# A change to a kernel

A Trainium2 kernel in raw Bass. Each change is traced through the code before it is run; then its result is given, and at the end why.

## The inputs

The reference program's inputs, by name, type and shape:

~~~text
x: float32 [3125, 96]
src: int32 [100000]
dst: int32 [100000]
L0_gnn_qW: float32 [96, 96]
L0_gnn_kW: float32 [96, 96]
L0_gnn_vW: float32 [96, 96]
L1_gnn_W: float32 [3, 96, 96]
L1_gnn_att_src: float32 [3, 4, 24]
L1_gnn_att_dst: float32 [3, 4, 24]
L1_gnn_bias: float32 [3, 96]
~~~

## The kernel

This version passes the check below. Parts that the changes do not touch are left out, as marked.

~~~python
from contextlib import ExitStack
import concourse.bass as bass
from concourse import mybir
F32 = mybir.dt.float32
BF16 = mybir.dt.bfloat16
I32 = mybir.dt.int32
U32 = mybir.dt.uint32
U16 = mybir.dt.uint16
ALU = mybir.AluOpType
ACT = mybir.ActivationFunctionType
AX_X = mybir.AxisListType.X
RMAX = bass.bass_isa.ReduceOp.max
P = 128
HEADS = 4
HS = 32
PLANES = 4
RING = 5
BIG = 1.0e30
LAYERS = 3
SPREAD = 60.0
COUNT = 256.0
OWN = 7
POOLED = 2
E_LO = 4.5399929762484854e-05
E_HI = 22026.465794806718
def build(nc, x, src, dst, q_w, k_w, v_w, gat_w, att_src, att_dst, gat_b, out):
    N, D = x.shape
    E = src.shape[0]
    DH = D // HEADS
    NB = -(-N // P)
    NR = NB * P
    FB = 5
    FC = FB * P
    NFC = NB // FB
    CH = 448
    NCH = -(-N // CH)
    NC = NCH * CH
    TAIL = N - (NB - 1) * P
    EP = 125
    ET = E // EP
    GROUPS = ET // PLANES
    CELLS = NR * NR
    HC = HEADS * HS + 2 * HEADS
    STEPS = NB // FB * NB
    AW = 400
    NA = NR // AW
    UR = 10
    ZN = CELLS // P // NR
    assert EP * ET == E and GROUPS * PLANES == ET and NB % RING == 0 and CELLS + EP < 2 ** 24
    with ExitStack() as ctx:
        def sb(name, shape, dt, span=ctx):
            return span.enter_context(nc.sbuf_tensor(name, shape, dt))
        def stage():
            return ExitStack()
        def psum(name, shape):
            return ctx.enter_context(nc.psum_tensor(name, shape, F32))
        def sem(name):
            return ctx.enter_context(nc.semaphore(name))
        plane = [nc.dram_tensor(f"plane{i}", (CELLS + P, 1), U16).ap() for i in range(PLANES)]
        plane_v = [a[0:CELLS, :].rearrange("(b p f) o -> b p (f o)", p=P, f=NR) for a in plane]
        counts = nc.dram_tensor("counts", (NR, NR), F32).ap()
        parts_q = nc.dram_tensor("parts_q", (P, 2, HEADS, NR), BF16).ap()
        parts_k = nc.dram_tensor("parts_k", (P, 2, HEADS, NR), BF16).ap()
        ROWS_Q, ROWS_K = ((0, 0, 1, 1), (0, 2, 1, 2)), ((0, 1, 0, 1), (2, 0, 2, 1))
        counts16 = nc.dram_tensor("counts16", (NR, NR), BF16).ap()
        ident = sb("ident", [P, P], F32)
        ident16 = sb("ident16", [P, P], BF16)
        den_sel = sb("den_sel", [P, P], F32)
        ones = sb("ones", [P, P], F32)
        zero16 = sb("zero16", [P, 512], BF16)
        featT = sb("featT", [P, NR], F32)
        x1 = sb("x1", [P, NB, P], F32)[:]
        outT = sb("outT", [P, NR], F32)
        total = outT[:, 0:NB * HEADS * (DH + 1)].rearrange("p (b h f) -> p b h f", h=HEADS, f=DH + 1)
        v_sb = sb("v_sb", [P, NB, P], F32)
        h_sb = v_sb
        square = outT[:, 0:NB * D].rearrange("p (b f) -> p b f", f=D)
        w_gat = sb("w_gat", [P, P], F32)
        w_gatT = sb("w_gatT", [P, P], F32)
        att_blk = sb("att_blk", [P, 2 * HEADS], F32)
        bias = sb("bias", [P, 1], F32)
# ... lines 82 to 87 left out
        step_max = sb("step_max", [P, RING], F32)
# ... lines 89 to 92 left out
        minus10 = sb("minus10", [P, 1], F32)
        plus10 = sb("plus10", [P, 1], F32)
# ... lines 95 to 114 left out
            addend = sb("addend", [EP, 4, PLANES], U16, span)
            piece = sb("piece", [P, 2, 3, NR], BF16, span)
            rest = sb("rest", [P, 2, AW], F32, span)
        with stage() as span:
            pl_in = sb("pl_in", [P, RING, PLANES, FC], U16, span)
            k_in = sb("k_in", [P, RING, 2, HEADS, P], BF16, span)
            q_in = sb("q_in", [P, 2, HEADS, FC], BF16, span)
            cnt = sb("cnt", [P, RING, FC], F32, span)
            cnt16 = sb("cnt16", [P, RING, FC], BF16, span)
            cntT = sb("cntT", [P, FB, RING * P], BF16, span)
            wts = sb("wts", [P, UR, FC], F32, span)
        early.close()
        with stage() as span:
# ... lines 128 to 159 left out
        psU = [acc[:, 0:2, 0:FC // 2], acc[:, 2:4, 0:FC // 2]]
        psW = acc[:, 4]
        psT = acc[:, 5].bitcast(BF16)
        G4 = [(m, g, min(4, NB - g)) for m, g in enumerate(range(0, NB, 4))]
        G3 = [(m, g, min(3, NB - g)) for m, g in enumerate(range(0, NB, 3))]
        LPREP = 2 + 2 * len(G3)
        MAXOPS = 1 + NB * (1 + HEADS)
# ... lines 167 to 180 left out
        s_plane = [sem(f"s_plane{i}") for i in range(RING)]
        s_kv = [sem(f"s_kv{i}") for i in range(RING)]
        s_pair = sem("s_pair")
        s_cnt = sem("s_cnt")
        s_qc = sem("s_qc")
        s_qk = sem("s_qk")
        s_exp = sem("s_exp")
        s_clip = sem("s_clip")
        s_w = sem("s_w")
        s_pv = sem("s_pv")
        s_tr = sem("s_tr")
        s_trev = sem("s_trev")
        s_store = sem("s_store")
        s_rsum, s_rpl, s_rop, s_rtr, s_rev, s_rst = (sem(n) for n in ("s_rsum", "s_rpl", "s_rop", "s_rtr", "s_rev", "s_rst"))
        s_proj = sem("s_proj")
        s_first = sem("s_first")
# ... lines 197 to 200 left out
        s_read = sem("s_read")
        s_c16 = sem("s_c16")
        s_tot = sem("s_tot")
# ... lines 204 to 256 left out
        def heads(ap):
            return ap.rearrange("p (h c) -> p h c", h=HEADS)
        def stand(eng):
            eng.sem_inc(s_stand, 1)
        def one(ap):
            return ap.rearrange("p b f -> p (b f)")
        block = ctx.enter_context(nc.Block())
        @block.sync
        def _(sp):
# ... lines 266 to 280 left out
                        for h in range(HEADS):
                            sp.dma_start(dest[g * HS:(g + 1) * HS, k, h, :], piece[h * HS:(h + 1) * HS, t, rows_of[k][g], :]
                                         ).then_inc(s_parts, 16)
            sp.wait_ge(s_parts, 16 * 64)
            for i in range(PLANES):
                sp.wait_ge(s_scat[i], 16 * GROUPS)
            with sp.Fori(0, NFC) as c:
                sp.wait_ge(s_qk, HEADS * (NB * c + RING))
                sp.dma_start(q_in[:].rearrange("p k h f -> p (k h) f"),
                             parts_q.rearrange("p k h n -> p (k h) n")[:, :, bass.ds(c * FC, FC)]).then_inc(s_qc, 16)
                with sp.Fori(0, NB // RING) as i:
                    for j in range(RING):
                        n = c * NB + i * RING + j
                        blk = i * RING + j
                        sp.wait_ge(s_qk, HEADS * (n + 1))
                        sp.dma_start(k_in[:, j].rearrange("p k h f -> p (k h) f"),
                                     parts_k.rearrange("p k h n -> p (k h) n")[:, :, bass.ds(blk * P, P)]).then_inc(s_kv[j], 16)
                        sp.wait_ge(s_cnt, n + 1)
                        for q in range(PLANES):
                            sp.dma_start(pl_in[:, j, q, :],
                                         plane_v[q][bass.ds(blk, 1), :, bass.ds(c * FC, FC)].rearrange("b p f -> p (b f)")
                                         ).then_inc(s_plane[j], 16)
            sp.wait_ge(s_store, 16 * (STEPS // RING) + 16)
            with sp.Fori(0, LAYERS) as l:
                sp.wait_ge(s_b2e, len(G4))
# ... lines 306 to 334 left out
                    def load(c, blk, j):
                        sp.dma_start(c_in[:, j, :], counts_v[bass.ds(blk, 1), :, bass.ds(c * CH, CH)]
                                     .rearrange("b p f -> p (b f)")).then_inc(s_c[j], 16)
                        sp.dma_start(h_in[:, j, :], one(h_sb[:, bass.ds(blk, 1), :])).then_inc(s_c[j], 16)
                        sp.dma_start(as_in[:, j, :], one(logit[:, bass.ds(blk, 1), 0:HEADS])).then_inc(s_c[j], 16)
# ... lines 340 to 368 left out
        def _(pool):
# ... lines 370 to 378 left out
            nc.gpsimd.affine_select(out=ident16[:], in_=ones[:], compare_op=ALU.is_equal, fill=0.0, base=0,
                                    pattern=[[-1, P]], channel_multiplier=1).then_inc(s_pool0, 1)
            nc.gpsimd.iota(dump_i[:], [[0, 1]], base=CELLS, channel_multiplier=1).then_inc(s_pool0, 1)
            pool.sem_inc(s_amax, 1)
            pool.sem_inc(s_comb, 1)
            pool.sem_inc(s_landed, 3)
            pool.wait_ge(s_zero, 16 * ZN * PLANES)
            def scatter(g, u):
                pool.wait_ge(s_cell, g + 2)
                if True:
                    for q in range(PLANES):
                        if not isinstance(g, int) or g > 0:
                            pool.wait_ge(s_scat[q], 16 * g)
                        stand(pool)
                        nc.gpsimd.indirect_dma_start(plane[q], bass.IndirectOffsetOnAxis(cell[:, u, q:q + 1], 0),
                                                     addend[:, u, q:q + 1], None, compute_op=ALU.add
                                                     ).then_inc(s_scat[q], 16)
                    pool.sem_inc(s_landed, 1)
            for u in range(4):
                scatter(u, u)
            with pool.Fori(1, GROUPS // 4) as i:
                for u in range(4):
                    scatter(i * 4 + u, u)
            with pool.Fori(0, STEPS // RING) as i:
                for j in range(RING):
                    n = i * RING + j
                    pool.wait_ge(s_cnt, n + 1 + RING)
                    stand(pool)
                    nc.gpsimd.tensor_copy(cnt16[:, j, :], cnt[:, j, :]).then_inc(s_c16, 1)
                    for h in range(POOLED):
                        pool.wait_ge(s_exp, n * HEADS + h + 1)
                        stand(pool)
                        w = wts[:, (j * HEADS + h) % UR, :]
                        nc.gpsimd.tensor_scalar(w, w, E_HI, E_LO, ALU.min, ALU.max).then_inc(s_clip, 1)
            with pool.Fori(0, LAYERS) as l:
                pool.wait_ge(s_ext, l + 1)
                stand(pool)
                nc.gpsimd.partition_all_reduce(extremes[:], extreme[:], P, RMAX).then_inc(s_ar, 1)
                pool.wait_ge(s_route, l + 1)
                stand(pool)
# ... lines 419 to 421 left out
                with pool.If(general == 1):
                    with pool.Fori(0, NCH) as c:
                        pool.wait_ge(s_rm, (g * NCH + c + 1) * MAXOPS)
                        stand(pool)
                        nc.gpsimd.partition_all_reduce(all_max, run_max, P, RMAX).then_inc(s_amax, 1)
                with pool.Else():
                    with pool.Fori(0, NFC) as c:
                        t = f * NFC + c
                        pool.wait_ge(s_fsum, (t + 1) * FB + 1)
                        def after(k):
                            pool.wait_ge(s_comb, 4 * t + k + 1)
                            stand(pool)
                        W = DH + 1
                        s4 = sums[:, :, 0:HEADS * 4 * W].rearrange("p d (h f) -> p d h f", h=HEADS)
                        both = s4[:, :, :, 0:2 * W]
                        stand(pool)
                        nc.gpsimd.tensor_tensor(both, both, s4[:, :, :, 2 * W:4 * W], ALU.add).then_inc(s_comb, 1)
                        after(1)
                        low = s4[:, :, :, W:2 * W]
# ... lines 441 to 451 left out
        def _(pe):
# ... lines 453 to 461 left out
            def bank(m):
                if m >= 2:
                    pe.wait_ge(s_pe, m - 1)
                return psP[:, m % 2, :]
# ... lines 466 to 479 left out
            for t in range(2):
                with pe.Fori(0, NA // 4) as i:
                    for u in range(4):
                        pe.wait_ge(s_rest, t * NA + i * 4 + u + 1)
                        nc.tensor.matmul(psS[:, u, 0:AW], w_pad[0:D, t, :], featT[0:D, bass.ds((i * 4 + u) * AW, AW)],
                                         start=True, stop=True).then_inc(s_proj, 1)
            with pe.Fori(0, GROUPS // 2) as i:
                for u in range(2):
                    pe.wait_ge(s_diag, i * 2 + u + 1)
                    pe.wait_ge(s_cell, i * 2 + u + 1)
                    nc.tensor.matmul(psD[0:EP, 0:PLANES * EP], ones[0:EP, 0:EP], diag[:, u, :],
                                     start=True, stop=True).then_inc(s_keyrow, 1)
            def scores(n, j, h, k):
                if h == 0:
                    pe.wait_ge(s_kv[j], 16 * (k + 1))
                pe.wait_ge(s_read, HEADS * n + h + 1)
                for half in range(2):
                    for t in range(2):
                        last = nc.tensor.matmul(psU[h % 2][:, half, :], k_in[:, j, t, h, :],
                                                q_in[:, t, h, half * (FC // 2):(half + 1) * (FC // 2)],
                                                start=(t == 0), stop=(t == 1))
                last.then_inc(s_qk, 1)
            def transposes(n, j):
                pe.wait_ge(s_c16, n + 1)
                pe.wait_ge(s_trev, n + 1)
                for d in range(FB):
                    last = nc.tensor.transpose(psT[:, d * P:(d + 1) * P], cnt16[:, j, d * P:(d + 1) * P], ident16[:])
                last.then_inc(s_tr, 1)
            def sums(n, blk, j, h):
                pe.wait_ge(s_w, HEADS * n + h + 1)
                for d in range(FB):
                    at = (d * HEADS + h) * (DH + 1)
                    last = nc.tensor.matmul(psW[:, at:at + DH + 1], wts[:, (j * HEADS + h) % UR, d * P:(d + 1) * P],
                                            v_sb[:, bass.ds(blk, 1), HS * h:HS * h + DH + 1].rearrange("p b f -> p (b f)"),
                                            start=False, stop=False, skip_group_check=True)
                last.then_inc(s_pv, 1)
            def clear_sums():
                nc.tensor.matmul(psO[:, 0:CH], zero16[:, 0:P], zero16[:, 0:CH],
                                 start=True, stop=False, skip_group_check=True)
            def spread_den():
                nc.tensor.matmul(psD[:, 0:CH], den_sel[:], num[:], start=True, stop=True).then_inc(s_den, 1)
            with pe.Fori(0, NFC) as c:
                k0 = c * (NB // RING)
                pe.wait_ge(s_tot, c + 1)
                pe.wait_ge(s_qc, 16 * (c + 1))
                nc.tensor.matmul(psW[:, 0:500], zero16[:, 0:P], zero16[:, 0:500], start=True, stop=False, skip_group_check=True)
                for h in range(HEADS):
                    scores(c * NB, 0, h, k0)
                with pe.Fori(0, NB // RING - 1) as i:
                    for j in range(RING):
                        n = c * NB + i * RING + j
                        for h in range(HEADS):
                            scores(n + 1, (j + 1) % RING, h, k0 + i + (j + 1) // RING)
                            if h == 0:
                                transposes(n, j)
                            sums(n, i * RING + j, j, h)
                for j in range(RING):
                    n = c * NB + NB - RING + j
                    for h in range(HEADS):
                        if j + 1 < RING:
                            scores(n + 1, j + 1, h, k0 + NB // RING - 1)
                        if h == 0:
                            transposes(n, j)
                        sums(n, NB - RING + j, j, h)
            pe.wait_ge(s_x1, 1)
            for m, g, k in G4:
                if m >= 2:
                    pe.wait_ge(s_b2e, m - 1)
                for b in range(k):
                    last = nc.tensor.transpose(psP[:, m % 2, b * P:(b + 1) * P], x1[:, g + b, :], ident[:])
                last.then_inc(s_b2, 1)
            pe.wait_ge(s_b2e, len(G4))
            with pe.Fori(0, LAYERS) as l:
# ... lines 553 to 555 left out
                pe.wait_ge(s_lpe, l * LPREP + 1)
                nc.tensor.matmul(psP[:, 1, 0:2 * HEADS], w_gatT[:], att_blk[:], start=True, stop=True).then_inc(s_lp, 1)
                pe.wait_ge(s_lpe, l * LPREP + 2)
                for m, g, k in G3:
# ... lines 560 to 571 left out
                with pe.If(general == 1):
                    with pe.Fori(0, NFC) as c:
                        with pe.Fori(0, NB) as b:
                            m = g * STEPS + c * NB + b
                            pe.wait_ge(s_rsum, m + 2)
                            pe.wait_ge(s_rev, m + 1)
                            for d in range(FB):
# ... lines 579 to 601 left out
                with pe.Else():
# ... lines 603 to 611 left out
                    W = DH + 1
# ... lines 613 to 648 left out
                    pe.wait_ge(s_fe, m - 1)
                for b in range(k):
                    last = nc.tensor.transpose(psP[:, m % 2, b * P:(b + 1) * P], featT[:, (g + b) * P:(g + b + 1) * P], ident[:])
                last.then_inc(s_f, 1)
        @block.scalar
        def _(act):
            act.sem_inc(s_read, 2)
            act.sem_inc(s_trev, 1)
            act.sem_inc(s_adre, HEADS)
            act.sem_inc(s_fsum, 1)
            act.sem_inc(s_store, 16)
            act.sem_inc(s_rev, 1)
            act.sem_inc(s_rst, 16)
            act.wait_ge(s_init, 1)
            m = 0
            for _, g, k in G4:
                act.wait_ge(s_pm, m + 1)
                nc.scalar.copy(featT[0:D, g * P:(g + k) * P], psP[0:D, m % 2, 0:k * P]).then_inc(s_pe, 1)
                m += 1
            for _, g, k in G4:
# ... lines 669 to 672 left out
            for t in range(2):
                with act.Fori(0, NA // 4) as i:
                    for u in range(4):
                        at = bass.ds((i * 4 + u) * AW, AW)
                        m = t * NA + i * 4 + u
                        act.wait_ge(s_proj, m + 1)
                        nc.scalar.copy(piece[:, t, 0, at], psS[:, u, 0:AW]).then_inc(s_first, 1)
                        act.wait_ge(s_rest, m + 5)
                        nc.scalar.copy(piece[:, t, 1, at], rest[:, u % 2, :]).then_inc(s_second, 1)
            rows16 = counts16.rearrange("(c d p) n -> c p d n", d=FB, p=P)
            with act.Fori(0, NFC) as c:
                with act.Fori(0, NB // RING) as i:
                    for j in range(RING):
                        n = c * NB + i * RING + j
                        for h in range(HEADS):
                            w = wts[:, (j * HEADS + h) % UR, :]
                            wv = w.rearrange("p (k f) -> p k f", k=2)
                            act.wait_ge(s_pv, HEADS * n + h + 1)
                            act.wait_ge(s_qk, HEADS * (n + RING) + h + 1)
                            if h < POOLED:
                                nc.scalar.activation(wv, psU[h % 2], ACT.Exp).then_inc(s_exp, 1)
                                act.wait_ge(s_exp, HEADS * n + h + 1)
                                act.sem_inc(s_read, 1)
                            else:
                                nc.scalar.activation(wv, psU[h % 2], ACT.Relu, bias=plus10[:]).then_inc(s_read, 1)
                                act.wait_ge(s_read, HEADS * n + h + 3)
                                nc.scalar.activation(w, w, ACT.Exp, bias=minus10[:]).then_inc(s_exp, 1)
                        act.wait_ge(s_tr, n + 1 + RING)
                        if j == 0:
                            act.wait_ge(s_store, 16 * (c * (NB // RING) + i + 1))
                        nc.scalar.copy(cntT[:, :, j * P:(j + 1) * P], psT[:, 0:FC].rearrange("p (d f) -> p d f", d=FB)).then_inc(s_trev, 1)
                    act.wait_ge(s_trev, (c * (NB // RING) + i + 1) * RING + 1)
                    act.dma_start(rows16[bass.ds(c, 1), :, :, bass.ds(i * RING * P, RING * P)].rearrange("c p d n -> p (c d) n"),
                                  cntT[:]).then_inc(s_store, 16)
            act.wait_ge(s_var, 1)
            nc.scalar.activation(stat[:, 2, :], stat[:, 1, :], ACT.Sqrt, bias=eps[:], scale=1.0 / D).then_inc(s_std, 1)
            for m, g, k in G4:
                act.wait_ge(s_b2, m + 1)
                nc.scalar.copy(featT[:, g * P:(g + k) * P], psP[:, m % 2, 0:k * P]).then_inc(s_b2e, 1)
            with act.Fori(0, LAYERS) as l:
                act.wait_ge(s_lp, l * (2 + len(G3)) + 1)
                nc.scalar.copy(w_gatT[:], psP[:, 0, 0:P]).then_inc(s_lpe, 1)
                act.wait_ge(s_lw, (l + 1) * 16 * (4 * HEADS + 1))
                nc.scalar.copy(w_cat[:, 0:P], w_gat[:])
                act.wait_ge(s_lp, l * (2 + len(G3)) + 2)
                nc.scalar.copy(w_cat[:, P:HC], psP[:, 1, 0:2 * HEADS]).then_inc(s_lpe, 1)
                for m, g, k in G3:
                    act.wait_ge(s_lp, l * (2 + len(G3)) + 3 + m)
                    ps = psP[:, m % 2, 0:k * HC].rearrange("p (b f) -> p b f", b=k)
                    nc.scalar.copy(h_sb[:, g:g + k, :].rearrange("p b (h c) -> p b h c", h=HEADS)[:, :, :, 0:DH],
                                   ps[:, :, 0:P].rearrange("p b (h c) -> p b h c", h=HEADS)[:, :, :, 0:DH]).then_inc(s_lpe, 1)
                    nc.scalar.copy(logit[:, g:g + k, :], ps[:, :, P:HC]).then_inc(s_lpe, 1)
                act.wait_ge(s_route, l + 1)
                stand(act)
# ... lines 727 to 729 left out
                with act.If(general == 1):
                    rows32 = counts.rearrange("(c d p) n -> c p d n", d=FB, p=P)
                    with act.Fori(0, NFC) as c:
                        with act.Fori(0, NB) as b:
# ... lines 734 to 736 left out
                            nc.scalar.copy(r_out[:, 0:512], acc[:, 0, :])
                            nc.scalar.copy(r_out[:, 512:FC], acc[:, 1, 0:FC - 512]).then_inc(s_rev, 1)
                            act.wait_ge(s_rev, m + 2)
                            act.dma_start(rows32[bass.ds(c, 1), :, :, bass.ds(b * P, P)].rearrange("c p d n -> p (c d) n"),
# ... lines 741 to 756 left out
                with act.Else():
# ... lines 758 to 761 left out
                    act.wait_ge(s_sc, 2 * f + 2)
                    nc.scalar.activation(scale_d[:], scale_d[:], ACT.Exp).then_inc(s_sce, 1)
                    for k in range(2):
                        for half in range(2):
                            act.wait_ge(s_term, 4 * f + 2 * k + half + 1)
                            a = slice(half * NB * HEADS // 2, (half + 1) * NB * HEADS // 2)
                            nc.scalar.copy(parts[:, a, k, :], terms[:, a, :]).then_inc(s_part, 1)
                    with act.Fori(0, NR // AW) as i:
                        for h in range(HEADS):
                            act.wait_ge(s_adr, (f * (NR // AW) + i) * HEADS + h + 1)
                            nc.scalar.copy(ad_row[:, h, bass.ds(i * AW, AW)], psS[:, h, 0:AW]).then_inc(s_adre, 1)
                    with act.Fori(0, NFC) as c:
                        t = f * NFC + c
                        act.wait_ge(s_head, HEADS * (t + 1) * NB + HEADS * RING)
                        act.wait_ge(s_comb, 4 * t + 1)
                        for d in range(FB):
                            nc.scalar.copy(sums[:, d, :], acc[:, d, 0:500]).then_inc(s_fsum, 1)
                    for m, gg, k in G4:
                        act.wait_ge(s_xt, f * len(G4) + m + 1)
                        nc.scalar.copy(featT[:, gg * P:(gg + k) * P], psP[:, m % 2, 0:k * P]).then_inc(s_xte, 1)
            act.wait_ge(s_var, 2)
            nc.scalar.activation(stat[:, 2, :], stat[:, 1, :], ACT.Sqrt, bias=eps[:], scale=1.0 / D).then_inc(s_std, 1)
        @block.vector
        def _(dve):
            steps = [0]
            def link(ins):
                steps[0] += 1
                ins.then_inc(s_chain, 1)
                dve.wait_ge(s_chain, steps[0])
            dve.sem_inc(s_cnt, RING)
            dve.sem_inc(s_rest, 4)
            for s in (s_tot, s_rsum):
                dve.sem_inc(s, 1)
            for s in (s_num, s_layer, s_cell):
                dve.sem_inc(s, 1)
            nc.vector.memset(x_sb[:], 0.0)
            nc.vector.memset(w_pad[:], 0.0)
            nc.vector.memset(w_gat[:], 0.0)
            nc.vector.memset(att_blk[:], 0.0)
# ... lines 801 to 826 left out
            NDUP = 5
            with dve.Fori(0, GROUPS // 4) as i:
                for u in range(4):
                    g = i * 4 + u
                    def after(k):
                        dve.wait_ge(s_dup, g * NDUP + k)
                    kq = bass.ds(g * PLANES, PLANES)
                    dve.wait_ge(s_landed, g + 1)
                    nc.vector.tensor_tensor(diag[:, u % 2, :].rearrange("p (q e) -> p q e", q=PLANES),
                                            ident[0:EP, 0:EP].unsqueeze(1).to_broadcast([EP, PLANES, EP]),
                                            key[:, kq].unsqueeze(2).to_broadcast([EP, PLANES, EP]), ALU.mult).then_inc(s_diag, 1)
                    dve.wait_ge(s_keyrow, g + 1)
                    nc.vector.tensor_tensor(same[:].rearrange("p (q e) -> p q e", q=PLANES),
# ... lines 840 to 842 left out
                    nc.vector.tensor_tensor(earlier[:].rearrange("p (q e) -> p q e", q=PLANES),
                                            same[:].rearrange("p (q e) -> p q e", q=PLANES),
                                            lower[:].unsqueeze(1).to_broadcast([EP, PLANES, EP]), ALU.mult).then_inc(s_dup, 1)
                    after(2)
                    nc.vector.tensor_reduce(n_earlier[:], earlier[:].rearrange("p (q e) -> p q e", q=PLANES), AX_X, ALU.add
                                            ).then_inc(s_dup, 1)
                    after(3)
                    nc.vector.scalar_tensor_tensor(kfirst[:], n_earlier[:], 0.0, keyd[:, kq], ALU.is_equal, ALU.mult).then_inc(s_dup, 1)
                    with nc.allow_low_precision("whole numbers up to 125"):
                        nc.vector.tensor_reduce(addend[:, u, :], same[:].rearrange("p (q e) -> p q e", q=PLANES), AX_X,
                                                ALU.add).then_inc(s_dup, 1)
                    after(5)
                    nc.vector.tensor_scalar(cell[:, u, :], kfirst[:], dump[:, 0:1], None, ALU.add).then_inc(s_cell, 1)
            dve.wait_ge(s_pe, len(G4))
            link(nc.vector.tensor_tensor(x_sb[:], x_sb[:], x_sb[:], ALU.add))
            def epilogue(c_now, floor, pv_done, num, den):
                dve.wait_ge(*pv_done)
                nc.vector.tensor_copy(num[:], psO[:, 0:CH]).then_inc(s_num, 1)
                dve.wait_ge(s_den, c_now + 1)
                nc.vector.tensor_scalar(den[:], psD[:, 0:CH], floor, None, ALU.add).then_inc(s_ep, 1)
                dve.wait_ge(s_ep, c_now * 3 + 1)
                nc.vector.reciprocal(den[:], den[:]).then_inc(s_ep, 1)
                dve.wait_ge(s_ep, c_now * 3 + 2)
            with dve.Fori(0, NFC) as c:
                with dve.Fori(0, NB // RING) as i:
                    for j in range(RING):
                        n = c * NB + i * RING + j
                        dve.wait_ge(s_plane[j], 16 * PLANES * (c * (NB // RING) + i + 1))
                        for q in (0, 2):
                            nc.vector.tensor_tensor(pl_in[:, j, q, :], pl_in[:, j, q, :], pl_in[:, j, q + 1, :], ALU.add
                                                    ).then_inc(s_pair, 1)
                        dve.wait_ge(s_pair, 2 * (n + 1))
                        dve.wait_ge(s_tr, n + 1)
                        stand(dve)
                        nc.vector.tensor_tensor_reduce(cnt[:, j, :], pl_in[:, j, 0, :], pl_in[:, j, 2, :], 1.0,
                                                       step_max[:, j:j + 1], ALU.add, ALU.max, step_max[:, j:j + 1]).then_inc(s_cnt, 1)
                        dve.wait_ge(s_cnt, n + 1 + RING)
                        for h in range(HEADS):
                            if h < POOLED:
                                dve.wait_ge(s_clip, POOLED * n + h + 1)
                            else:
                                dve.wait_ge(s_exp, HEADS * n + h + 1)
                            w = wts[:, (j * HEADS + h) % UR, :]
                            nc.vector.scalar_tensor_tensor(w, w, E_HI, cnt[:, j, :], ALU.min, ALU.mult).then_inc(s_w, 1)
                dve.wait_ge(s_pv, HEADS * NB * (c + 1) + UR)
                nc.vector.tensor_copy(total[:, bass.ds(c * FB, FB), :, :],
                                      psW[:, 0:500].rearrange("p (d h f) -> p d h f", d=FB, h=HEADS)).then_inc(s_tot, 1)
            dve.wait_ge(s_tot, NFC + 1)
            link(nc.vector.tensor_scalar(rden[:], total[:, :, :, DH:DH + 1].rearrange("p b h o -> p b (h o)"), 1e-8, None, ALU.add))
            link(nc.vector.reciprocal(rden[:], rden[:]))
            link(nc.vector.tensor_tensor(total[:, :, :, 0:DH], total[:, :, :, 0:DH],
                                         rden[:].unsqueeze(3).to_broadcast([P, NB, HEADS, DH]), ALU.mult))
            x_heads = x_sb[:].rearrange("p b (h c) -> p b h c", h=HEADS)
            link(nc.vector.tensor_tensor(x_heads, x_heads, total[:, :, :, 0:DH], ALU.add))
            def layernorm(n, x_sb):
                link(nc.vector.tensor_reduce(stat[:, 0, :], x_sb, AX_X, ALU.add))
                link(nc.vector.tensor_scalar(stat[:, 0, :], stat[:, 0, :], 1.0 / D, None, ALU.mult))
                link(nc.vector.tensor_tensor(x_sb, x_sb, stat[:, 0, :].unsqueeze(2).to_broadcast([P, NB, D]), ALU.subtract))
                link(nc.vector.tensor_tensor(square, x_sb, x_sb, ALU.mult))
                nc.vector.tensor_reduce(stat[:, 1, :], square, AX_X, ALU.add).then_inc(s_var, 1)
                dve.wait_ge(s_std, n)
                link(nc.vector.reciprocal(stat[:, 3, :], stat[:, 2, :]))
            def wide(ap):
                return ap.rearrange("p b (h c) -> p b h c", h=HEADS)[:, :, :, 0:DH]
            def narrow(ap):
                return ap.rearrange("p b (h c) -> p b h c", h=HEADS)
            link(nc.vector.memset(x1, 0.0))
            layernorm(1, x_sb[:])
            nc.vector.tensor_tensor(wide(x1), narrow(x_sb[:]),
                                    stat[:, 3, :].unsqueeze(2).unsqueeze(3).to_broadcast([P, NB, HEADS, DH]), ALU.mult).then_inc(s_x1, 1)
            link(nc.vector.tensor_reduce(extreme[:, 2 * HEADS:2 * HEADS + 1], step_max[:], AX_X, ALU.max))
            def heads_of(flat):
                return flat.rearrange("p (h f) -> p h f", h=HEADS)
            with dve.Fori(0, LAYERS) as l:
# ... lines 917 to 1002 left out
                with dve.Else():
                    W = DH + 1
                    top = extremes[:, 0:HEADS].unsqueeze(1).to_broadcast([P, NB, HEADS])
                    own = [0]
                    def link2(ins, k):
                        own[0] += 1
                        ins.then_inc(s_own, 1)
                        dve.wait_ge(s_own, OWN * f + own[0])
# ... lines 1011 to 1064 left out
_INS = ["x", "src", "dst", "L0_gnn_qW", "L0_gnn_kW", "L0_gnn_vW", "L1_gnn_W", "L1_gnn_att_src", "L1_gnn_att_dst", "L1_gnn_bias"]
def kernel(**inputs):
# ... lines 1067 to 1072 left out
    for name in _INS:
        a = _np.ascontiguousarray(inputs[name])
        arrays[f"in_{name}_dram"] = a
        args.append(nc.dram_tensor(f"in_{name}_dram", a.shape, _mybir.dt.from_np(a.dtype), kind="ExternalInput").ap())
    x = inputs["x"]
    args.append(nc.dram_tensor("out_0_dram", x.shape, _mybir.dt.float32, kind="ExternalOutput").ap())
# ... lines 1079 to 1082 left out
~~~

## The check

Each version is built for the chip and then run in the instruction-level simulator with its race detector on. The run must end, and the outputs must be finite and agree with the reference within bounds. A version can fail by a data race, a semaphore race, a deadlock, NaN or inf, wrong values, a read of memory that it has not written, or a refusal by the build. The simulator fills memory that was never written with NaN and refuses most reads of bytes that still belong to an earlier tile.

## Change 1, to the kernel above

~~~diff
--- before.py
+++ after.py
@@ -20,8 +20,8 @@
 SPREAD = 60.0
 COUNT = 256.0
 OWN = 7
-POOLED = 2
-E_LO = 4.5399929762484854e-05
+CLIPPED = 3
+SKEW = 6
 E_HI = 22026.465794806718
 def build(nc, x, src, dst, q_w, k_w, v_w, gat_w, att_src, att_dst, gat_b, out):
     N, D = x.shape
@@ -68,8 +68,9 @@
         den_sel = sb("den_sel", [P, P], F32)
         ones = sb("ones", [P, P], F32)
         zero16 = sb("zero16", [P, 512], BF16)
-        featT = sb("featT", [P, NR], F32)
-        x1 = sb("x1", [P, NB, P], F32)[:]
+        feat_x1 = sb("feat_x1", [P, 2 * NR], F32)
+        featT = feat_x1[:, 0:NR]
+        x1 = feat_x1[:, NR:].rearrange("p (b f) -> p b f", f=P)
         outT = sb("outT", [P, NR], F32)
         total = outT[:, 0:NB * HEADS * (DH + 1)].rearrange("p (b h f) -> p b h f", h=HEADS, f=DH + 1)
         v_sb = sb("v_sb", [P, NB, P], F32)
@@ -118,7 +119,8 @@
         with stage() as span:
             pl_in = sb("pl_in", [P, RING, PLANES, FC], U16, span)
             k_in = sb("k_in", [P, RING, 2, HEADS, P], BF16, span)
-            q_in = sb("q_in", [P, 2, HEADS, FC], BF16, span)
+            q_first = sb("q_first", [P, HEADS, NR], BF16, span)[:]
+            q_second = feat_x1[:].bitcast(BF16).rearrange("p (h n) -> p h n", h=HEADS)
             cnt = sb("cnt", [P, RING, FC], F32, span)
             cnt16 = sb("cnt16", [P, RING, FC], BF16, span)
             cntT = sb("cntT", [P, FB, RING * P], BF16, span)
@@ -187,6 +189,7 @@
         s_exp = sem("s_exp")
         s_clip = sem("s_clip")
         s_w = sem("s_w")
+        s_wlast = sem("s_wlast")
         s_pv = sem("s_pv")
         s_tr = sem("s_tr")
         s_trev = sem("s_trev")
@@ -284,10 +287,9 @@
             sp.wait_ge(s_parts, 16 * 64)
             for i in range(PLANES):
                 sp.wait_ge(s_scat[i], 16 * GROUPS)
+            sp.dma_start(q_first, parts_q[:, 0, :, :]).then_inc(s_qc, 16)
+            sp.dma_start(q_second, parts_q[:, 1, :, :]).then_inc(s_qc, 16)
             with sp.Fori(0, NFC) as c:
-                sp.wait_ge(s_qk, HEADS * (NB * c + RING))
-                sp.dma_start(q_in[:].rearrange("p k h f -> p (k h) f"),
-                             parts_q.rearrange("p k h n -> p (k h) n")[:, :, bass.ds(c * FC, FC)]).then_inc(s_qc, 16)
                 with sp.Fori(0, NB // RING) as i:
                     for j in range(RING):
                         n = c * NB + i * RING + j
@@ -402,14 +404,12 @@
             with pool.Fori(0, STEPS // RING) as i:
                 for j in range(RING):
                     n = i * RING + j
-                    pool.wait_ge(s_cnt, n + 1 + RING)
-                    stand(pool)
-                    nc.gpsimd.tensor_copy(cnt16[:, j, :], cnt[:, j, :]).then_inc(s_c16, 1)
-                    for h in range(POOLED):
+                    for h in range(CLIPPED):
+                        pool.wait_ge(s_cnt, n + 1 + RING)
                         pool.wait_ge(s_exp, n * HEADS + h + 1)
                         stand(pool)
                         w = wts[:, (j * HEADS + h) % UR, :]
-                        nc.gpsimd.tensor_scalar(w, w, E_HI, E_LO, ALU.min, ALU.max).then_inc(s_clip, 1)
+                        nc.gpsimd.tensor_tensor(w, w, cnt[:, j, :], ALU.mult).then_inc(s_w, 1)
             with pool.Fori(0, LAYERS) as l:
                 pool.wait_ge(s_ext, l + 1)
                 stand(pool)
@@ -489,14 +489,17 @@
                     pe.wait_ge(s_cell, i * 2 + u + 1)
                     nc.tensor.matmul(psD[0:EP, 0:PLANES * EP], ones[0:EP, 0:EP], diag[:, u, :],
                                      start=True, stop=True).then_inc(s_keyrow, 1)
-            def scores(n, j, h, k):
+            def scores(c, n, j, h, k):
                 if h == 0:
                     pe.wait_ge(s_kv[j], 16 * (k + 1))
-                pe.wait_ge(s_read, HEADS * n + h + 1)
+                if (h - 2) % HEADS == HEADS - 1:
+                    pe.wait_ge(s_read, n + 1)
+                else:
+                    pe.wait_ge(s_clip, CLIPPED * n + (CLIPPED, 0, CLIPPED + 1, CLIPPED + 2)[h])
                 for half in range(2):
-                    for t in range(2):
+                    for t, q in enumerate((q_first, q_second)):
                         last = nc.tensor.matmul(psU[h % 2][:, half, :], k_in[:, j, t, h, :],
-                                                q_in[:, t, h, half * (FC // 2):(half + 1) * (FC // 2)],
+                                                q[:, h, bass.ds(c * FC + half * (FC // 2), FC // 2)],
                                                 start=(t == 0), stop=(t == 1))
                 last.then_inc(s_qk, 1)
             def transposes(n, j):
@@ -506,7 +509,10 @@
                     last = nc.tensor.transpose(psT[:, d * P:(d + 1) * P], cnt16[:, j, d * P:(d + 1) * P], ident16[:])
                 last.then_inc(s_tr, 1)
             def sums(n, blk, j, h):
-                pe.wait_ge(s_w, HEADS * n + h + 1)
+                if h == HEADS - 1:
+                    pe.wait_ge(s_wlast, n + 1)
+                else:
+                    pe.wait_ge(s_w, CLIPPED * n + h + 1)
                 for d in range(FB):
                     at = (d * HEADS + h) * (DH + 1)
                     last = nc.tensor.matmul(psW[:, at:at + DH + 1], wts[:, (j * HEADS + h) % UR, d * P:(d + 1) * P],
@@ -518,29 +524,30 @@
                                  start=True, stop=False, skip_group_check=True)
             def spread_den():
                 nc.tensor.matmul(psD[:, 0:CH], den_sel[:], num[:], start=True, stop=True).then_inc(s_den, 1)
-            with pe.Fori(0, NFC) as c:
-                k0 = c * (NB // RING)
+            def step(c, i, j, last):
+                n = c * NB + i * RING + j
+                for h in range(HEADS):
+                    more, hh = divmod(h + SKEW, HEADS)
+                    if not (last and j + more >= RING):
+                        scores(c + (j + more) // RING if isinstance(i, int) else c, n + more, (j + more) % RING, hh,
+                               c * (NB // RING) + i + (j + more) // RING)
+                    if h == 0:
+                        transposes(n, j)
+                    sums(n, i * RING + j, j, h)
+            def chunk(c, last):
                 pe.wait_ge(s_tot, c + 1)
-                pe.wait_ge(s_qc, 16 * (c + 1))
                 nc.tensor.matmul(psW[:, 0:500], zero16[:, 0:P], zero16[:, 0:500], start=True, stop=False, skip_group_check=True)
-                for h in range(HEADS):
-                    scores(c * NB, 0, h, k0)
                 with pe.Fori(0, NB // RING - 1) as i:
                     for j in range(RING):
-                        n = c * NB + i * RING + j
-                        for h in range(HEADS):
-                            scores(n + 1, (j + 1) % RING, h, k0 + i + (j + 1) // RING)
-                            if h == 0:
-                                transposes(n, j)
-                            sums(n, i * RING + j, j, h)
+                        step(c, i, j, False)
                 for j in range(RING):
-                    n = c * NB + NB - RING + j
-                    for h in range(HEADS):
-                        if j + 1 < RING:
-                            scores(n + 1, j + 1, h, k0 + NB // RING - 1)
-                        if h == 0:
-                            transposes(n, j)
-                        sums(n, NB - RING + j, j, h)
+                    step(c, NB // RING - 1, j, last)
+            pe.wait_ge(s_qc, 32)
+            for u in range(SKEW):
+                scores(0, u // HEADS, u // HEADS, u % HEADS, 0)
+            with pe.Fori(0, NFC - 1) as c:
+                chunk(c, False)
+            chunk(NFC - 1, True)
             pe.wait_ge(s_x1, 1)
             for m, g, k in G4:
                 if m >= 2:
@@ -652,8 +659,9 @@
                 last.then_inc(s_f, 1)
         @block.scalar
         def _(act):
-            act.sem_inc(s_read, 2)
+            act.sem_inc(s_read, 1)
             act.sem_inc(s_trev, 1)
+            act.sem_inc(s_tot, 1)
             act.sem_inc(s_adre, HEADS)
             act.sem_inc(s_fsum, 1)
             act.sem_inc(s_store, 16)
@@ -680,30 +688,54 @@
                         act.wait_ge(s_rest, m + 5)
                         nc.scalar.copy(piece[:, t, 1, at], rest[:, u % 2, :]).then_inc(s_second, 1)
             rows16 = counts16.rearrange("(c d p) n -> c p d n", d=FB, p=P)
-            with act.Fori(0, NFC) as c:
-                with act.Fori(0, NB // RING) as i:
-                    for j in range(RING):
-                        n = c * NB + i * RING + j
-                        for h in range(HEADS):
-                            w = wts[:, (j * HEADS + h) % UR, :]
-                            wv = w.rearrange("p (k f) -> p k f", k=2)
-                            act.wait_ge(s_pv, HEADS * n + h + 1)
-                            act.wait_ge(s_qk, HEADS * (n + RING) + h + 1)
-                            if h < POOLED:
-                                nc.scalar.activation(wv, psU[h % 2], ACT.Exp).then_inc(s_exp, 1)
-                                act.wait_ge(s_exp, HEADS * n + h + 1)
-                                act.sem_inc(s_read, 1)
-                            else:
-                                nc.scalar.activation(wv, psU[h % 2], ACT.Relu, bias=plus10[:]).then_inc(s_read, 1)
-                                act.wait_ge(s_read, HEADS * n + h + 3)
-                                nc.scalar.activation(w, w, ACT.Exp, bias=minus10[:]).then_inc(s_exp, 1)
-                        act.wait_ge(s_tr, n + 1 + RING)
-                        if j == 0:
-                            act.wait_ge(s_store, 16 * (c * (NB // RING) + i + 1))
-                        nc.scalar.copy(cntT[:, :, j * P:(j + 1) * P], psT[:, 0:FC].rearrange("p (d f) -> p d f", d=FB)).then_inc(s_trev, 1)
-                    act.wait_ge(s_trev, (c * (NB // RING) + i + 1) * RING + 1)
+            def exps(n, j):
+                act.wait_ge(s_cnt, n + 1 + RING)
+                nc.scalar.copy(cnt16[:, j, :], cnt[:, j, :]).then_inc(s_c16, 1)
+                for h in range(HEADS):
+                    w = wts[:, (j * HEADS + h) % UR, :]
+                    if h < CLIPPED:
+                        act.wait_ge(s_clip, CLIPPED * (n + 1) + h + 1)
+                        nc.scalar.activation(w, w, ACT.Exp).then_inc(s_exp, 1)
+                    else:
+                        act.wait_ge(s_pv, HEADS * n + h + 1)
+                        act.wait_ge(s_qk, HEADS * (n + RING) + h + 1)
+                        nc.scalar.activation(w.rearrange("p (k f) -> p k f", k=2), psU[h % 2], ACT.Relu, bias=plus10[:]
+                                             ).then_inc(s_read, 1)
+                        act.wait_ge(s_read, n + 2)
+                        nc.scalar.activation(w, w, ACT.Exp, bias=minus10[:]).then_inc(s_exp, 1)
+            def turned(c, i, j):
+                k = c * (NB // RING) + i
+                act.wait_ge(s_tr, k * RING + j + 1 + RING)
+                if j == 0:
+                    act.wait_ge(s_store, 16 * (k + 1))
+                nc.scalar.copy(cntT[:, :, j * P:(j + 1) * P], psT[:, 0:FC].rearrange("p (d f) -> p d f", d=FB)).then_inc(s_trev, 1)
+                if j == RING - 1:
+                    act.wait_ge(s_trev, (k + 1) * RING + 1)
                     act.dma_start(rows16[bass.ds(c, 1), :, :, bass.ds(i * RING * P, RING * P)].rearrange("c p d n -> p (c d) n"),
                                   cntT[:]).then_inc(s_store, 16)
+            def chunk_sums(c):
+                act.wait_ge(s_pv, HEADS * NB * (c + 1) + UR)
+                nc.scalar.copy(total[:, bass.ds(c * FB, FB), :, :],
+                               psW[:, 0:500].rearrange("p (d h f) -> p d h f", d=FB, h=HEADS)).then_inc(s_tot, 1)
+            exps(0, 0)
+            turned(0, 0, 0)
+            def chunk(c, last):
+                with act.Fori(0, NB // RING - 1) as i:
+                    for jj in range(RING):
+                        j = (jj + 1) % RING
+                        exps(c * NB + i * RING + jj + 1, j)
+                        turned(c, i + (jj + 1) // RING, j)
+                for j in range(1, RING):
+                    exps(c * NB + NB - RING + j, j)
+                    turned(c, NB // RING - 1, j)
+                if not last:
+                    exps((c + 1) * NB, 0)
+                chunk_sums(c)
+                if not last:
+                    turned(c + 1, 0, 0)
+            with act.Fori(0, NFC - 1) as c:
+                chunk(c, False)
+            chunk(NFC - 1, True)
             act.wait_ge(s_var, 1)
             nc.scalar.activation(stat[:, 2, :], stat[:, 1, :], ACT.Sqrt, bias=eps[:], scale=1.0 / D).then_inc(s_std, 1)
             for m, g, k in G4:
@@ -789,9 +821,9 @@
                 ins.then_inc(s_chain, 1)
                 dve.wait_ge(s_chain, steps[0])
             dve.sem_inc(s_cnt, RING)
+            dve.sem_inc(s_clip, CLIPPED)
             dve.sem_inc(s_rest, 4)
-            for s in (s_tot, s_rsum):
-                dve.sem_inc(s, 1)
+            dve.sem_inc(s_rsum, 1)
             for s in (s_num, s_layer, s_cell):
                 dve.sem_inc(s, 1)
             nc.vector.memset(x_sb[:], 0.0)
@@ -863,30 +895,52 @@
                 dve.wait_ge(s_ep, c_now * 3 + 1)
                 nc.vector.reciprocal(den[:], den[:]).then_inc(s_ep, 1)
                 dve.wait_ge(s_ep, c_now * 3 + 2)
-            with dve.Fori(0, NFC) as c:
-                with dve.Fori(0, NB // RING) as i:
+            def pair(n, k, j, q):
+                if q == 0:
+                    dve.wait_ge(s_plane[j], 16 * PLANES * (k + 1))
+                nc.vector.tensor_tensor(pl_in[:, j, q, :], pl_in[:, j, q, :], pl_in[:, j, q + 1, :], ALU.add).then_inc(s_pair, 1)
+            def count(n, j):
+                dve.wait_ge(s_pair, 2 * n + 2)
+                dve.wait_ge(s_tr, n + 1)
+                stand(dve)
+                nc.vector.tensor_tensor_reduce(cnt[:, j, :], pl_in[:, j, 0, :], pl_in[:, j, 2, :], 1.0,
+                                               step_max[:, j:j + 1], ALU.add, ALU.max, step_max[:, j:j + 1]).then_inc(s_cnt, 1)
+            def clip(n, j, h):
+                dve.wait_ge(s_pv, HEADS * n + h + 1)
+                dve.wait_ge(s_qk, HEADS * (n + RING) + h + 1)
+                nc.vector.tensor_scalar(wts[:, (j * HEADS + h) % UR, :].rearrange("p (k f) -> p k f", k=2), psU[h % 2],
+                                        10.0, -10.0, ALU.min, ALU.max).then_inc(s_clip, 1)
+            def last_head(n, j):
+                dve.wait_ge(s_exp, HEADS * (n + 1))
+                dve.wait_ge(s_cnt, n + 1 + RING)
+                w = wts[:, (j * HEADS + HEADS - 1) % UR, :]
+                nc.vector.scalar_tensor_tensor(w, w, E_HI, cnt[:, j, :], ALU.min, ALU.mult).then_inc(s_wlast, 1)
+            def step(n, k, j, more):
+                jj, kk = (j + 1) % RING, k + (j + 1) // RING
+                if more:
+                    clip(n + 1, jj, 0)
+                    pair(n + 1, kk, jj, 0)
+                    clip(n + 1, jj, 1)
+                    pair(n + 1, kk, jj, 2)
+                last_head(n, j)
+                if more:
+                    clip(n + 1, jj, 2)
+                    count(n + 1, jj)
+            for q in (0, 2):
+                pair(0, 0, 0, q)
+            for h in range(CLIPPED):
+                clip(0, 0, h)
+            count(0, 0)
+            def chunk(c, last):
+                with dve.Fori(0, NB // RING - last) as i:
                     for j in range(RING):
-                        n = c * NB + i * RING + j
-                        dve.wait_ge(s_plane[j], 16 * PLANES * (c * (NB // RING) + i + 1))
-                        for q in (0, 2):
-                            nc.vector.tensor_tensor(pl_in[:, j, q, :], pl_in[:, j, q, :], pl_in[:, j, q + 1, :], ALU.add
-                                                    ).then_inc(s_pair, 1)
-                        dve.wait_ge(s_pair, 2 * (n + 1))
-                        dve.wait_ge(s_tr, n + 1)
-                        stand(dve)
-                        nc.vector.tensor_tensor_reduce(cnt[:, j, :], pl_in[:, j, 0, :], pl_in[:, j, 2, :], 1.0,
-                                                       step_max[:, j:j + 1], ALU.add, ALU.max, step_max[:, j:j + 1]).then_inc(s_cnt, 1)
-                        dve.wait_ge(s_cnt, n + 1 + RING)
-                        for h in range(HEADS):
-                            if h < POOLED:
-                                dve.wait_ge(s_clip, POOLED * n + h + 1)
-                            else:
-                                dve.wait_ge(s_exp, HEADS * n + h + 1)
-                            w = wts[:, (j * HEADS + h) % UR, :]
-                            nc.vector.scalar_tensor_tensor(w, w, E_HI, cnt[:, j, :], ALU.min, ALU.mult).then_inc(s_w, 1)
-                dve.wait_ge(s_pv, HEADS * NB * (c + 1) + UR)
-                nc.vector.tensor_copy(total[:, bass.ds(c * FB, FB), :, :],
-                                      psW[:, 0:500].rearrange("p (d h f) -> p d h f", d=FB, h=HEADS)).then_inc(s_tot, 1)
+                        step(c * NB + i * RING + j, c * (NB // RING) + i, j, True)
+                if last:
+                    for j in range(RING):
+                        step(STEPS - RING + j, STEPS // RING - 1, j, j < RING - 1)
+            with dve.Fori(0, NFC - 1) as c:
+                chunk(c, 0)
+            chunk(NFC - 1, 1)
             dve.wait_ge(s_tot, NFC + 1)
             link(nc.vector.tensor_scalar(rden[:], total[:, :, :, DH:DH + 1].rearrange("p b h o -> p b (h o)"), 1e-8, None, ALU.add))
             link(nc.vector.reciprocal(rden[:], rden[:]))
~~~

### Trace

1. Hunks in order.
   - Constants: `POOLED` and `E_LO` go; `CLIPPED = 3` and `SKEW = 6` come.
   - `featT` and `x1` become halves of `feat_x1`. `q_in` is replaced by `q_first` plus `q_second`, the latter laid over `feat_x1`.
   - New semaphore `s_wlast`.
   - SP: two Q loads up front; the per-chunk load and its `s_qk` wait go.
   - Pool: `cnt16` copy and clamp go; multiply by `cnt` for three heads, counted on `s_w`.
   - PE: `scores` waits on `s_clip` or `s_read` and runs 6 units ahead; `sums` waits on `s_w` or `s_wlast`.
   - ACT: seeds `s_read` 1 and `s_tot` 1; makes `cnt16`, the Exps and the `total` copy.
   - DVE: seeds `s_clip` 3; clips three heads out of `psU`, pairs and counts one step ahead, multiplies the last head.

2. Shapes. AW = 400 must divide NR and 500 = 20(DH+1), which gives DH = 24 and fits NB = 25, NR = 3200, NFC = 5, FC = 640. `feat_x1` is 25600 B, read as 12800 bf16 = 4 × 3200, which the rearrange needs. `q_first` is 25600 B against 10240 B for `q_in`, so growth is 15360 B. The printed tensors of that stage sum to 112640 B; the persistent ones printed, with modest additions, come to some 67 KiB. The `early` tensors are left out, so the total cannot be formed, but about 28 KiB remains for them under the 208 KiB.

3. Does `q_second` overwrite a live `featT`? The load follows `sp.wait_ge(s_parts, 16 * 64)`. The stores counted there read `piece`, written after `s_proj` by ACT, and PE's projections read `featT` before that; the Trainium skill's tensor engine page says matmuls complete in program order. Earlier v projections are therefore finished too. At the other end, DVE's `memset(x1, 0.0)` stands behind `dve.wait_ge(s_tot, NFC + 1)`, which ACT raises only after every `s_pv`, hence after every score. `featT` is rewritten after `s_b2`, later still. Setup lines 801 to 826 are left out. Both `x1` (memset, then wide write) and `featT` (full-partition copies) are refilled.

4. Who orders `q_first` for PE? Two DMAs give 32; `pe.wait_ge(s_qc, 32)` is the full sum. No later load changes Q, so the removed `s_qk` wait has nothing left to guard.

5. `psU` reuse. Scores (n,h) overwrites the unit two earlier.
   - h=0 waits `s_clip` 3n+3: seed 3 plus all clips before n, including (n-1,2).
   - h=1: (1-2)%4 = 3, so `s_read` n+1: seed 1 plus n Relus.
   - h=2 waits 3n+4, clip (n,0); h=3 waits 3n+5, clip (n,1).
   At n=0 these are 3, 1, 4, 5. All four match their reader, so no same-bank pair is left loose.

6. `wts` slots. RING·HEADS = 20 makes the slot u%10. `clip` waits `s_pv` u+1; the seed is left out, but the chunk-end wait `HEADS * NB * (c + 1) + UR` implies UR = 10, hence sums of u-10 are complete. The chain is clip, ACT Exp at `s_clip` 3(n+1)+h+1, Pool at `s_exp` 4n+h+1, PE at `s_w` 3n+h+1. For n=7, h=1 those are 26, 30 and 23, each exactly its producer. Head 3: Relu, `s_read` n+2, Exp, `s_exp` 4(n+1), then `s_wlast` n+1.

7. Is `cnt[:, j]` rewritten while Pool still multiplies by it? `count(n)` waits `s_tr` n+1, transposes of n-5, which does not cover Pool. But DVE issued `clip(n, jj, 2)` just before, waiting `s_pv` 4n+3: sums unit 4n-8, head 0 of step n-2, done. PE passed all `s_w` of n-5 before that. ACT's `cnt16` read at n-5 precedes its transposes. For `cnt16`, ACT itself passed `turned` of n-5. Ordered on all sides.

8. DVE's own hazards. `count` waits `s_pair` 2n+2, both pairs. `pair` q=2 has no plane wait, but q=0 already waited 16·4(k+1) for all four planes. `step_max` column j is revisited five steps on, with `last_head` waiting `s_cnt` n+1+RING between; the final reduce follows the last such wait. SP refills `pl_in` after count n-5.

9. Can the new skew deadlock? First trips: PE issues units 0 to 3 as clips (0,0), (0,1) arrive; unit 4 needs clip (0,2); unit 5 needs Relu (0,3). ACT reaches that after `count(0,0)`, which DVE does without needing PE transposes because of the seed. PE step 0: unit 6 needs clip (1,0), first in DVE's `step`; transposes(0) needs `s_c16` 1, done. Sums(0,0) needs Pool, done. Unit 7 needs clip (1,1). Unit 8 needs clip (1,2), after `last_head(0)`, which needs `s_exp` 4 and, from DVE's own `count(0,0)`, `s_cnt` 6. Unit 9 needs Relu (1,3): ACT passes `turned(0,0,0)` on transposes(0), then `exps(1, 1)` with `s_pv` 8 ≤ 10. Sums(0,3) needs `s_wlast` 1, already raised. The middle repeats this; clip unit 4n+6 needs sums 4n-4, already behind PE.

10. Chunk border. In step 24 PE issues units of steps 25 and 26; the last, (26,1), needs Relu (25,3). ACT runs `exps((c + 1) * NB, 0)` before `chunk_sums(c)`, so that arrives. Then sums(24,3) fills `s_pv` to 110, ACT copies `psW` and raises `s_tot` to 2, and PE's clear for chunk 1 waits for 2. `turned(c + 1, 0, 0)` comes after it, as transposes(25) does on PE. Head order in SP: `k_in` of 26 needs scores of 21, behind.

11. Indices. Inside PE's Fori `i` reaches 3, so j+more carries only to block row 4, and column chunk c is right. In the tail `i` is int 4 and the carry moves c up by one. `s_kv` is c·5+4+1 for j=4, the next round. Last chunk: j=3 keeps more=1 only, j=4 issues none, so totals are 125 steps. ACT: jj=4 gives j=0 with i+1; tail j=1..4. DVE: 5 trips per chunk, 4 plus tail for the last. The store wait 16(k+1) with seed 16 matches k earlier stores.

12. Operands. Pool touches only `wts` and `cnt` in SBUF, as the skill's PSUM page requires. DVE's clip has one PSUM input and writes SBUF; ACT reads fp32 `psW`. `total` has moved writer, but its first reader waits on `s_tot`. Values: exp of a clip to ±10 replaces clamping exp; head 3 keeps its Relu form with `E_HI`. Both agree with the old arithmetic to rounding. Uses of `POOLED`, `E_LO` or `s_read` in lines left out cannot be judged.

13. Weighing. No fault was found. The riskiest access is the rewrite of `cnt[:, j]` beside Pool's multiply, closed by `dve.wait_ge(s_pv, HEADS * n + h + 1)` in `clip`. Next comes the `feat_x1` overlay, closed by `s_parts` and `s_tot`. Unseen space is the residual doubt. The version is expected to pass.

Verdict before the run: it passes the check (chance of passing: 84 in 100).

### Result

The version passed the check.

## Why change 1 passed

A near version deadlocked:

~~~text
DeadlockException: Deadlock detected!
simulate(): machine quiescent with 26 timeline(s) still parked — deadlock:
  Core 0: DVE waits for PE, PE waits for DVE.
  The program has branches, so an instruction said to be still to come may never run.
  Core 0: DVE is stuck at I-5077 (TensorScalarPtr, kernel.py:892): s_qk (Sem130) is 120 and must be >= 121. PE I-1577 (Matmult, kernel.py:500) adds 1 on each pass of its loop, and PE is stuck in that loop at I-2404; 39 more instructions would add to it.
[cut]
~~~

From that version to this one:

~~~diff
--- before.py
+++ after.py
@@ -69,6 +69,7 @@
         ones = sb("ones", [P, P], F32)
         zero16 = sb("zero16", [P, 512], BF16)
-        featT = sb("featT", [P, NR], F32)
-        x1 = sb("x1", [P, NB, P], F32)[:]
+        feat_x1 = sb("feat_x1", [P, 2 * NR], F32)
+        featT = feat_x1[:, 0:NR]
+        x1 = feat_x1[:, NR:].rearrange("p (b f) -> p b f", f=P)
         outT = sb("outT", [P, NR], F32)
         total = outT[:, 0:NB * HEADS * (DH + 1)].rearrange("p (b h f) -> p b h f", h=HEADS, f=DH + 1)
@@ -119,5 +120,6 @@
             pl_in = sb("pl_in", [P, RING, PLANES, FC], U16, span)
             k_in = sb("k_in", [P, RING, 2, HEADS, P], BF16, span)
-            q_in = sb("q_in", [P, 2, HEADS, FC], BF16, span)
+            q_first = sb("q_first", [P, HEADS, NR], BF16, span)[:]
+            q_second = feat_x1[:].bitcast(BF16).rearrange("p (h n) -> p h n", h=HEADS)
             cnt = sb("cnt", [P, RING, FC], F32, span)
             cnt16 = sb("cnt16", [P, RING, FC], BF16, span)
@@ -286,8 +288,7 @@
             for i in range(PLANES):
                 sp.wait_ge(s_scat[i], 16 * GROUPS)
+            sp.dma_start(q_first, parts_q[:, 0, :, :]).then_inc(s_qc, 16)
+            sp.dma_start(q_second, parts_q[:, 1, :, :]).then_inc(s_qc, 16)
             with sp.Fori(0, NFC) as c:
-                sp.wait_ge(s_qk, HEADS * (NB * c + RING))
-                sp.dma_start(q_in[:].rearrange("p k h f -> p (k h) f"),
-                             parts_q.rearrange("p k h n -> p (k h) n")[:, :, bass.ds(c * FC, FC)]).then_inc(s_qc, 16)
                 with sp.Fori(0, NB // RING) as i:
                     for j in range(RING):
@@ -489,5 +490,5 @@
                     nc.tensor.matmul(psD[0:EP, 0:PLANES * EP], ones[0:EP, 0:EP], diag[:, u, :],
                                      start=True, stop=True).then_inc(s_keyrow, 1)
-            def scores(n, j, h, k):
+            def scores(c, n, j, h, k):
                 if h == 0:
                     pe.wait_ge(s_kv[j], 16 * (k + 1))
@@ -497,7 +498,7 @@
                     pe.wait_ge(s_clip, CLIPPED * n + (CLIPPED, 0, CLIPPED + 1, CLIPPED + 2)[h])
                 for half in range(2):
-                    for t in range(2):
+                    for t, q in enumerate((q_first, q_second)):
                         last = nc.tensor.matmul(psU[h % 2][:, half, :], k_in[:, j, t, h, :],
-                                                q_in[:, t, h, half * (FC // 2):(half + 1) * (FC // 2)],
+                                                q[:, h, bass.ds(c * FC + half * (FC // 2), FC // 2)],
                                                 start=(t == 0), stop=(t == 1))
                 last.then_inc(s_qk, 1)
@@ -524,30 +525,28 @@
             def spread_den():
                 nc.tensor.matmul(psD[:, 0:CH], den_sel[:], num[:], start=True, stop=True).then_inc(s_den, 1)
-            with pe.Fori(0, NFC) as c:
-                k0 = c * (NB // RING)
-                pe.wait_ge(s_qc, 16 * (c + 1))
-                def ahead(n, i, j, h):
-                    step, hh = divmod(h + SKEW, HEADS)
-                    scores(n + step, (j + step) % RING, hh, k0 + i + (j + step) // RING)
-                for u in range(SKEW):
-                    scores(c * NB + u // HEADS, u // HEADS, u % HEADS, k0)
+            def step(c, i, j, last):
+                n = c * NB + i * RING + j
+                for h in range(HEADS):
+                    more, hh = divmod(h + SKEW, HEADS)
+                    if not (last and j + more >= RING):
+                        scores(c + (j + more) // RING if isinstance(i, int) else c, n + more, (j + more) % RING, hh,
+                               c * (NB // RING) + i + (j + more) // RING)
+                    if h == 0:
+                        transposes(n, j)
+                    sums(n, i * RING + j, j, h)
+            def chunk(c, last):
                 pe.wait_ge(s_tot, c + 1)
                 nc.tensor.matmul(psW[:, 0:500], zero16[:, 0:P], zero16[:, 0:500], start=True, stop=False, skip_group_check=True)
                 with pe.Fori(0, NB // RING - 1) as i:
                     for j in range(RING):
-                        n = c * NB + i * RING + j
-                        for h in range(HEADS):
-                            ahead(n, i, j, h)
-                            if h == 0:
-                                transposes(n, j)
-                            sums(n, i * RING + j, j, h)
+                        step(c, i, j, False)
                 for j in range(RING):
-                    n = c * NB + NB - RING + j
-                    for h in range(HEADS):
-                        if j * HEADS + h + SKEW < RING * HEADS:
-                            ahead(n, NB // RING - 1, j, h)
-                        if h == 0:
-                            transposes(n, j)
-                        sums(n, NB - RING + j, j, h)
+                    step(c, NB // RING - 1, j, last)
+            pe.wait_ge(s_qc, 32)
+            for u in range(SKEW):
+                scores(0, u // HEADS, u // HEADS, u % HEADS, 0)
+            with pe.Fori(0, NFC - 1) as c:
+                chunk(c, False)
+            chunk(NFC - 1, True)
             pe.wait_ge(s_x1, 1)
             for m, g, k in G4:
@@ -690,32 +689,52 @@
                         nc.scalar.copy(piece[:, t, 1, at], rest[:, u % 2, :]).then_inc(s_second, 1)
             rows16 = counts16.rearrange("(c d p) n -> c p d n", d=FB, p=P)
-            with act.Fori(0, NFC) as c:
-                with act.Fori(0, NB // RING) as i:
-                    for j in range(RING):
-                        n = c * NB + i * RING + j
-                        act.wait_ge(s_cnt, n + 1 + RING)
-                        nc.scalar.copy(cnt16[:, j, :], cnt[:, j, :]).then_inc(s_c16, 1)
-                        for h in range(HEADS):
-                            w = wts[:, (j * HEADS + h) % UR, :]
-                            if h < CLIPPED:
-                                act.wait_ge(s_clip, CLIPPED * (n + 1) + h + 1)
-                                nc.scalar.activation(w, w, ACT.Exp).then_inc(s_exp, 1)
-                            else:
-                                act.wait_ge(s_pv, HEADS * n + h + 1)
-                                act.wait_ge(s_qk, HEADS * (n + RING) + h + 1)
-                                nc.scalar.activation(w.rearrange("p (k f) -> p k f", k=2), psU[h % 2], ACT.Relu, bias=plus10[:]
-                                                     ).then_inc(s_read, 1)
-                                act.wait_ge(s_read, n + 2)
-                                nc.scalar.activation(w, w, ACT.Exp, bias=minus10[:]).then_inc(s_exp, 1)
-                        act.wait_ge(s_tr, n + 1 + RING)
-                        if j == 0:
-                            act.wait_ge(s_store, 16 * (c * (NB // RING) + i + 1))
-                        nc.scalar.copy(cntT[:, :, j * P:(j + 1) * P], psT[:, 0:FC].rearrange("p (d f) -> p d f", d=FB)).then_inc(s_trev, 1)
-                    act.wait_ge(s_trev, (c * (NB // RING) + i + 1) * RING + 1)
+            def exps(n, j):
+                act.wait_ge(s_cnt, n + 1 + RING)
+                nc.scalar.copy(cnt16[:, j, :], cnt[:, j, :]).then_inc(s_c16, 1)
+                for h in range(HEADS):
+                    w = wts[:, (j * HEADS + h) % UR, :]
+                    if h < CLIPPED:
+                        act.wait_ge(s_clip, CLIPPED * (n + 1) + h + 1)
+                        nc.scalar.activation(w, w, ACT.Exp).then_inc(s_exp, 1)
+                    else:
+                        act.wait_ge(s_pv, HEADS * n + h + 1)
+                        act.wait_ge(s_qk, HEADS * (n + RING) + h + 1)
+                        nc.scalar.activation(w.rearrange("p (k f) -> p k f", k=2), psU[h % 2], ACT.Relu, bias=plus10[:]
+                                             ).then_inc(s_read, 1)
+                        act.wait_ge(s_read, n + 2)
+                        nc.scalar.activation(w, w, ACT.Exp, bias=minus10[:]).then_inc(s_exp, 1)
+            def turned(c, i, j):
+                k = c * (NB // RING) + i
+                act.wait_ge(s_tr, k * RING + j + 1 + RING)
+                if j == 0:
+                    act.wait_ge(s_store, 16 * (k + 1))
+                nc.scalar.copy(cntT[:, :, j * P:(j + 1) * P], psT[:, 0:FC].rearrange("p (d f) -> p d f", d=FB)).then_inc(s_trev, 1)
+                if j == RING - 1:
+                    act.wait_ge(s_trev, (k + 1) * RING + 1)
                     act.dma_start(rows16[bass.ds(c, 1), :, :, bass.ds(i * RING * P, RING * P)].rearrange("c p d n -> p (c d) n"),
                                   cntT[:]).then_inc(s_store, 16)
+            def chunk_sums(c):
                 act.wait_ge(s_pv, HEADS * NB * (c + 1) + UR)
                 nc.scalar.copy(total[:, bass.ds(c * FB, FB), :, :],
                                psW[:, 0:500].rearrange("p (d h f) -> p d h f", d=FB, h=HEADS)).then_inc(s_tot, 1)
+            exps(0, 0)
+            turned(0, 0, 0)
+            def chunk(c, last):
+                with act.Fori(0, NB // RING - 1) as i:
+                    for jj in range(RING):
+                        j = (jj + 1) % RING
+                        exps(c * NB + i * RING + jj + 1, j)
+                        turned(c, i + (jj + 1) // RING, j)
+                for j in range(1, RING):
+                    exps(c * NB + NB - RING + j, j)
+                    turned(c, NB // RING - 1, j)
+                if not last:
+                    exps((c + 1) * NB, 0)
+                chunk_sums(c)
+                if not last:
+                    turned(c + 1, 0, 0)
+            with act.Fori(0, NFC - 1) as c:
+                chunk(c, False)
+            chunk(NFC - 1, True)
             act.wait_ge(s_var, 1)
             nc.scalar.activation(stat[:, 2, :], stat[:, 1, :], ACT.Sqrt, bias=eps[:], scale=1.0 / D).then_inc(s_std, 1)
~~~

The easiest place to break is the chunk border. In `step`, DVE issues `clip(n + 1, jj, 0)` before `last_head(n, j)`. At n=24 that clip needs `s_qk` ≥ 4·30+1 = 121, the first score of step 25.

The near version's PE tail issued scores only under `if j * HEADS + h + SKEW < RING * HEADS:`. That left `s_qk` at the 20 that its waits allow for plus 100 = 120. PE then had to finish `sums`, likely at `s_wlast` 25 for step 24. Only `last_head(24)` raises it, behind the blocked clip. The message prints that DVE and PE wait for each other, and the values 120 and 121 of `s_qk`; the semaphore on which PE waits is not in the printed part.

Now the tail calls `step(c, NB // RING - 1, j, last)`, which skips scores only in the last chunk. Two other changes make this possible:

- Q stays resident in `q_first` and `q_second`, so chunk c+1 can be scored while chunk c is still being summed.
- ACT runs `exps((c + 1) * NB, 0)` before `chunk_sums(c)`. Scores (26,1) need `s_read` 27, the Relu of step 25, and PE issues them before sums(24,3). The old ACT order would close a second cycle (not run).

The rule comes from the code and the message: each engine obeys its waits in program order, so an increment queued behind a blocked wait never comes.

On a chip. No chip run of this version is shown, and a pass in the simulator leaves that open.

The trace in hindsight. Step 10 decided it: it carries (25,·) and (26,1) across the border and finds Relu (25,3) ahead of `chunk_sums(c)`. Step 9 gives DVE's order only for the first trips. Neither step names DVE's clip (25,0) at `s_qk` 121, which is where the near version stuck.

Step 2 is false in "about 28 KiB remains": 208 − 110 (112640 B) − 67 is 31 KiB. Its 67 KiB rested on guessed additions, and the `early` tensors are left out.

The waits, seeds and unit numbers of steps 5 to 11 recount correctly. Step 3 leaned partly on left-out setup, and step 12 left the unseen uses open. The pass settles the doubts about space, left-out names and the build for this checker.

To carry over. When one engine is made to run ahead across a loop border, check at that border that every producer it waits on also crosses ahead. Then list what each engine queues before the increment that the others need.
